# A change to a kernel

A Trainium2 kernel in raw Bass. Each change is traced through the code before it is run; then its result is given, and at the end why.

## The inputs

From the reference program:

~~~python
kernel_name = 'mk_recurrent_d2_jaxref_r4_14fd29'
~~~

The reference program's inputs, by name, type and shape:

~~~text
L0_attn_x: float32 [2, 2048, 256]
L0_attn_Wq: float32 [256, 256]
L0_attn_bq: float32 [256]
L0_attn_Wk: float32 [256, 256]
L0_attn_bk: float32 [256]
L0_attn_Wv: float32 [256, 256]
L0_attn_bv: float32 [256]
L0_attn_Wo: float32 [256, 256]
L0_attn_bo: float32 [256]
L0_attn_layerscale: float32 [256]
L0_ffn_router_weight: float32 [16, 256]
L0_ffn_e_bias: float32 [16]
L0_ffn_gate_w: float32 [16, 128, 256]
L0_ffn_up_w: float32 [16, 128, 256]
L0_ffn_down_w: float32 [16, 256, 128]
L0_ffn_sh_gate_w: float32 [256, 256]
L0_ffn_sh_up_w: float32 [256, 256]
L0_ffn_sh_down_w: float32 [256, 256]
L1_attn_k: float32 [2048, 256]
L1_attn_v: float32 [2048, 256]
L1_ffn_W1: float32 [1024, 256]
L1_ffn_b1: float32 [1024]
L1_ffn_W2: float32 [256, 1024]
L1_ffn_b2: float32 [256]
~~~

## The kernel

This version passes the check below. Parts that the changes do not touch are left out, as marked.

~~~python
from contextlib import ExitStack
import math
import concourse.bass as bass
from concourse import mybir
P = 128
D = 256
KC = D // P
B, S = 2, 2048
T = B * S
TT = T // P
G4 = 4
NCH = TT // G4
CW = G4 * P
E = 16
TOPK, GROUPS, GTOP = 4, 4, 2
ROUTE_SCALE = 2.5
EPG = E // GROUPS
NE = E + 2
IM = 128
NSLOT_T = TOPK * T // P + E
NSLOT = NSLOT_T * P
# ... lines 22 to 25 left out
EPS = 1e-5
# ... lines 27 to 45 left out
def build(nc, a, out):
    with ExitStack() as ctx:
# ... lines 48 to 56 left out
        yg_d = dram("yg_d", [NSLOT, D])
# ... lines 58 to 66 left out
        x_c, s0_c, xn_c, moe_c, x1_c, f_c = (chunks(v) for v in (x_rows, s0_d, xn_d, moe_d, x1_d, f_d))
        out_c = chunks(out.rearrange("b s d -> (b s) d"))
        xn_t, sh_t, moe_t = (v.rearrange("(n p) d -> n p d", p=P) for v in (xn_d, sh_d, moe_d))
# ... lines 70 to 74 left out
        reg_e = sb("reg_e", [P, NE * 512 + NE * D])
# ... lines 76 to 82 left out
        vb = vp
# ... lines 84 to 114 left out
        slot_i = sb("slot_i", [P, TOPK, TT], I32)
# ... lines 116 to 128 left out
        icol = sb("icol", [P, 4, TOPK], I32)
        xin = sb("xin", [P, 2, G4, D])
# ... lines 131 to 140 left out
        xn = reg_w[:, 0:2048].rearrange("p (b m d) -> p b m d", b=2, d=D)
# ... lines 142 to 148 left out
        cross_h = kb1[:, 2048:4096].rearrange("p (b t e) -> p b t e", b=4, e=E)
# ... lines 150 to 156 left out
        YR = 4
        yg = reg_e[:, 9216:9216 + YR * TOPK * D].rearrange("p (r k d) -> p r k d", r=YR, d=D)
        ysh = reg_e[:, 6144:6144 + YR * D].rearrange("p (r d) -> p r d", d=D)
        cres = reg_e[:, 8704:9216].rearrange("p (r d) -> p r d", d=D)
# ... lines 161 to 171 left out
        st_vb = reg_e[:, 9216:9216 + 4096].rearrange("p (n d) -> p n d", d=D)
# ... lines 173 to 192 left out
        bank = ([ctx.enter_context(nc.psum_tensor(f"bank{i}", [P, 512], F32)) for i in range(4)] +
                [sums[:, i * 512:(i + 1) * 512] for i in range(4)])
        s_bank, a_bank = bank[:4], bank[4:]
        x_all = reg_qk[:, :].rearrange("p (n m d) -> p n m d", m=G4, d=D)
        xn4 = [xn[:, 0, :, :], xn[:, 1, :, :], xin[:, 0, :, :], xin[:, 1, :, :]]
# ... lines 198 to 206 left out
        KN = NB // P // 2
# ... lines 208 to 212 left out
        def rows(ap):
            return ap.rearrange("(t p) d -> p t d", p=P)
# ... lines 215 to 220 left out
        def one(ap, n):
            return ap[bass.ds(n, 1)].rearrange("o p m d -> p (o m) d")
        SX = 2 * NCH
        def first_step(c):
            return isinstance(c, int) and c == 0
        def by(eng, n, m, body, head=0, pauses={}):
            for c in range(head):
                body(c, c % m, c // m, True)
            cuts = [head] + [c for c in pauses if c < n - m] + [n - m]
            for lo, hi in zip(cuts, cuts[1:]):
                if lo in pauses:
                    pauses[lo]()
                if hi > lo:
                    with eng.Fori(lo // m, hi // m) as g:
                        for i in range(m):
                            body(m * g + i, i, g, True)
            if n - m in pauses:
                pauses[n - m]()
            for i in range(m):
                body(n - m + i, i, n // m - 1, False)
        CR = 4
        def at(k):
            return k + 1 + CR
        def open_(eng, *sems):
            for q in sems:
                eng.sem_inc(q, CR)
        def gate(eng, waits):
            for q, count in waits:
                eng.wait_ge(q, count)
        ld = {n: sem("ld_" + n) for n in ("qk", "o_v", "rw", "gate_up", "down", "sh", "bank", "w12", "small", "vb")}
# ... lines 251 to 258 left out
        ex = {n: sem("ex_" + n) for n in ("turned", "hi", "lo")}
# ... lines 260 to 318 left out
        xn_st = [sem(f"xn_st{i}") for i in range(2)] + q4_st
        XN0 = 16 * (NCH // 4)
        ln = {n: sem("ln_" + n) for n in ("mv", "ve", "rs", "nmr", "xn", "mm", "hi", "lo")}
# ... lines 322 to 324 left out
        shx = {n: sem("shx_" + n) for n in ("gu", "sig", "t1", "h", "hi", "lo", "dn", "ev")}
        eo_ld = sem("eo_ld")
        pk_made = sem("pk_made")
        col_made, col_seen = sem("col_made"), sem("col_seen")
        rt_col = sem("rt_col")
        cross_made = sem("cross_made")
# ... lines 331 to 333 left out
        rex_st = [sem(f"rex_st{i}") for i in range(2)]
        zero_st = sem("zero_st")
        zero_src = sem("zero_src")
# ... lines 337 to 343 stand in the diff
        sh_ld, SH0 = xr_ld, 16 * (TT // 4)
        y_ld = [sem(f"y_ld{i}") for i in range(YR)]
        cb_step, cb_sig, cb_done = sem("cb_step"), sem("cb_sig"), sem("cb_done")
        cb_st = [sem(f"cb_st{i}") for i in range(2)]
        rt_sel, rt_cnt = sem("rt_sel"), sem("rt_cnt")
        q4 = {n: sem("q4_" + n) for n in ("m2", "x1", "mv", "ve", "rs", "nmr", "xn", "t1", "h1", "l1",
                                         "gm", "nn", "rn", "qs", "t2", "h2", "l2")}
        g_ld = [sem(f"g_ld{i}") for i in range(2)]
        q4_ld = [sem(f"q4_ld{i}") for i in range(2)]
        vb_hi, vb_lo = sem("vb_hi"), sem("vb_lo")
        mixes = []
        mx_first, mx_act, mx_hi, mx_lo, mx_second, mx_read, mx_evac = (
            sem("mx_" + n) for n in ("first", "act", "hi", "lo", "second", "read", "evac"))
        mx_st = [[sem(f"mx_st{n}{i}") for i in range(2)] for n in ("a", "f")]
        class Mix:
# ... lines 359 to 384 left out
            def ch(self, c):
                return self.c0 + c
            def st(self, g):
                return 16 * (self.s0 + g) + 16
        THREE = ((0, 0), (1, 0), (0, 1))
        at_mix = [Mix(S // CW, S // P,
# ... lines 391 to 407 left out
        end_x = [(ln["lo"], at(2 * NCH - 1)), (w_lo, WP_SLOT)]
        end_ex = [(ex["lo"], at(EX_JOBS - 1)), (ex["hi"], at(EX_JOBS - 1))]
        end_pj = [[(pj[n], at((b + 1) * (S // P) - 1)) for n in ("qlo", "vlo")] for b in range(B)]
        end_sc = [(q, 16 * TT) for q in xr_st]
        end_sh = [(shx["ev"], at(SX - 1)), (shx["lo"], at(SX - 1)), (rt_done, 1), (w_lo, W_SLOTS)]
        end_rt = [(rt_done, 2)]
        end_mo = [(rex["ev"], at(NSLOT_T // 2 - 1))] + [(q, 16 * (NSLOT_T // 4) + 16) for q in rex_st]
        end_late = [(tn_made, 2), (kn_step, 3 * KC)]
# ... lines 416 to 423 stand in the diff
        @block.sync
        def _(sp):
            def load(dst, src, name, **how):
                sp.dma_start(dst, src, **how).then_inc(ld[name], 16)
            for q in shx_st + rex_st + cb_st + [q for m in mx_st for q in m]:
                sp.sem_inc(q, 16)
            def load_x_all(c):
                sp.dma_start(x_all[:, c, :, :], x_c[c]).then_inc(x_ld[c], 16)
# ... lines 432 to 434 left out
            load(st_wq, rows(a["L0_attn_Wq"]), "qk")
            load(st_wk, rows(a["L0_attn_Wk"]), "qk")
            load(st_wo, rows(a["L0_attn_Wo"]), "o_v")
            load(st_wv, rows(a["L0_attn_Wv"]), "o_v")
            load_x_all(2)
            load(st_sg, rows(a["L0_ffn_sh_gate_w"]), "sh")
            load(st_su, rows(a["L0_ffn_sh_up_w"]), "sh")
            load(st_sd, rows(a["L0_ffn_sh_down_w"]), "sh")
            for c in range(3, NCH):
# ... lines 444 to 449 stand in the diff
                    load_small(bias3[r:r + 1, n * D:(n + 1) * D], row1(a[name]))
            load_small(bvf[:, :], a["L0_attn_bv"].rearrange("(t p) -> p t", p=P), allow_slow_non_contiguous=True)
            for dst, name in ((eb_b, "L0_ffn_e_bias"), (bo_b, "L0_attn_bo"), (ls_b, "L0_attn_layerscale"),
# ... lines 453 to 461 stand in the diff
                load(st_down[:, :, t, :], a["L0_ffn_down_w"][:, t * P:(t + 1) * P, :].rearrange("e h i -> h e i"),
                     "down")
# ... lines 464 to 474 left out
            def load_xr(c, i, g, more):
                if not first_step(g):
                    sp.wait_ge(xr_st[i], 16 * TOPK * g)
                sp.dma_start(xr[:, i, :], xn_t[bass.ds(c, 1)].rearrange("o p d -> p (o d)")).then_inc(xr_ld[i], 16)
# ... lines 479 to 492 left out
            def load_slots(c, r):
                sp.dma_start(xs[:, r, :, :], one(xg_p, c)).then_inc(rex_ld[r], 16)
# ... lines 495 to 513 left out
            def slots(c, i, g, more):
# ... lines 515 to 517 left out
                sp.dma_start(one(yg_p, c), yres[:, i % 2, :, :]).then_inc(rex_st[i % 2], 16)
# ... lines 519 to 522 left out
            def load_shared(c, i):
                sp.dma_start(ysh[:, i, :], sh_t[bass.ds(c, 1)].rearrange("o p d -> p (o d)")
                             ).then_inc(sh_ld[i], 16)
            for c in range(YR):
                load_shared(c, c)
            def load_parts(n, i):
                sp.dma_start(gin[i], one(moe_c, n)).then_inc(g_ld[i], 16)
                sp.dma_start(sin[i], one(s0_c, n)).then_inc(g_ld[i], 16)
            def load_x(n, i):
                sp.dma_start(xin[:, i, :, :], one(x_c, n)).then_inc(q4_ld[i], 16)
# ... lines 533 to 576 stand in the diff
                if c + 2 < NCH:
                    x1_out(c + 2)
                if c:
                    ff_store(c - 1, (c - 1) % 2, None, None)
            def load2(n, i):
                sp.dma_start(gl[i], one(f_c, n)).then_inc(bk_ld[i], 16)
                sp.dma_start(xl[i], one(x1_c, n)).then_inc(bk_ld[i], 16)
            sp.wait_ge(ff_mix.stored[0], ff_mix.st(NCH // 2))
# ... lines 585 to 593 left out
            def out_halves(c, i):
                for h in range(2):
                    sp.wait_ge(bk_mix.evac_done, at(bk_mix.ch(c)) + h)
                    sp.dma_start(out_c[c][:, 2 * h:2 * h + 2, :], fbuf[i][:, 2 * h:2 * h + 2, :]
                                 ).then_inc(bk_mix.stored[i], 16)
# ... lines 599 to 606 left out
            sp.wait_ge(bk_mix.stored[0], bk_mix.st(NCH // 2))
            sp.wait_ge(bk_mix.stored[1], bk_mix.st(NCH // 2) + 16)
        @block.gpsimd
        def _(pool):
            pool.memset(ident[:, :], 0.0).then_inc(ident_zero, 1)
            pool.wait_ge(ident_zero, 1)
            pool.affine_select(out=ident[:, :], in_=ident[:, :], compare_op=ALU.not_equal, fill=1.0, base=0,
                               pattern=[[-1, P]], channel_multiplier=1).then_inc(ready_id, 1)
# ... lines 615 to 617 left out
            pool.affine_select(out=before_h[:, :], in_=before_h[:, :], compare_op=ALU.is_ge, fill=0.0, base=-1,
                               pattern=[[1, P]], channel_multiplier=-1).then_inc(ready_id, 1)
            pool.memset(ones_h[:, :], 1.0).then_inc(ready_id, 1)
# ... lines 621 to 635 stand in the diff
                pool.tensor_tensor(sx_hT[1][:, c2, e % 2, :], sx_hh[:, e % 2, :], sx_hT[0][:, c2, e % 2, :],
                                   ALU.subtract).then_inc(shx["lo"], 1)
            by(pool, SX, 4, shared_lo)
            def scatter_row(c, k):
                at_slot = bass.IndirectOffsetOnAxis(ap=slot_i[:, k, c:c + 1], axis=0)
                pool.indirect_dma_start(out=xg_d, out_offset=at_slot, in_=xr[:, c % 4, :], in_offset=None
                                        ).then_inc(xr_st[c % 4], 16)
            beside = [0, 0] + [1 if t < 4 or t % 2 else 2 for t in range(2, S // P)]
            ROWS_BESIDE = sum(beside)
            def rows_beside(c):
                return range(sum(beside[:c]), sum(beside[:c + 1]))
            def scatter(c):
                pool.wait_ge(xr_ld[c % 4], 16 * (c // 4) + 16)
                pool.tensor_copy(icol[:, c % 4, :], slot_i[:, :, c]).then_inc(col_made, 1)
                pool.wait_ge(col_made, c - ROWS_BESIDE // TOPK + 1)
                pool.sem_inc(col_seen, 1)
                for k in range(TOPK):
                    at_slot = bass.IndirectOffsetOnAxis(ap=icol[:, c % 4, k:k + 1], axis=0)
                    pool.indirect_dma_start(out=xg_d, out_offset=at_slot, in_=xr[:, c % 4, :], in_offset=None
                                            ).then_inc(xr_st[c % 4], 16)
            def gather_row(c, k):
                at_slot = bass.IndirectOffsetOnAxis(ap=slot_i[:, k, c:c + 1], axis=0)
                pool.indirect_dma_start(out=yg[:, c % YR, k, :], out_offset=None, in_=yg_d, in_offset=at_slot
# ... lines 659 to 675 stand in the diff
                for k in range(KC):
                    src = st_k[:, k * KN:(k + 1) * KN, :]
                    pool.tensor_scalar(kn[0][k], src, K_S, None, ALU.mult).then_inc(kn_step, 1)
                    pool.wait_ge(kn_step, 3 * k + 1)
                    pool.tensor_scalar(src, src, K_S, None, ALU.mult).then_inc(kn_step, 1)
                    pool.wait_ge(kn_step, 3 * k + 2)
                    pool.tensor_tensor(kn[1][k], src, kn[0][k], ALU.subtract).then_inc(kn_step, 1)
# ... lines 683 to 702 left out
            for b in range(B):
# ... lines 704 to 707 left out
                def qk_rows(c, i, g, more):
# ... lines 709 to 712 left out
                    if b == 0 and c >= 2:
# ... lines 714 to 716 left out
                        for r in rows_beside(c):
                            if r % TOPK == 0:
                                pool.wait_ge(xr_ld[r // TOPK % 4], 16 * (r // TOPK // 4) + 16)
# ... lines 720 to 729 left out
            def row_powers(c):
                i = c % 2
                pool.wait_ge(q4["ve"], at(c))
                pool.wait_ge(q4["xn"], at(c - 2))
# ... lines 734 to 753 left out
        def _(pe):
# ... lines 755 to 758 left out
            def turn_weights(s):
                if s >= 3:
                    pe.wait_ge(w_lo, s - 2)
                if s == RW:
                    pe.wait_ge(ld["rw"], 16)
                    for k in range(KC):
                        mm = pe.transpose(w_bank(s)[:, k * E:(k + 1) * E], st_rw[:, k * P:(k + 1) * P], ident[0:E, 0:E])
                elif s < WP_SLOT:
                    need, blocks = jobs[s - 1][0:2]
                    pe.wait_ge(ld[need[0]], 16 * {"qk": 2, "o_v": 2, "sh": 3}[need[0]])
# ... lines 769 to 791 left out
            def route(c):
                pe.wait_ge(ln["lo"], at(2 * c + 1))
# ... lines 794 to 948 left out
            def turn_late(c, j):
# ... lines 950 to 953 left out
                flat, lo = (tern_flat, c * (8 * P)) if n == 0 else (kn_flat, ((c + 2) & 3) * (4 * 8 * P) + (n - 1) * 8 * P)
# ... lines 955 to 970 left out
            def attention_loop(m, tile_ready, rows_ready, beside):
                def second(c, j):
# ... lines 973 to 975 left out
                    if j == 0:
                        pe.wait_ge(m.evac_read, at(m.ch(c - 2)))
# ... lines 978 to 995 left out
            def mix(m, at_step=None, tile_ready=None, rows_ready=None, chunk_ready=None, sums_free=None, side=None,
                    head=2, ahead=None):
                def second(c, i, j):
                    k = m.step(c, j)
                    pe.wait_ge(m.lo_done, at(k))
                    if first_step(c) and rows_ready:
                        rows_ready(j)
                    if j == 0:
                        pe.wait_ge(m.evac_read, at(m.ch(c - 2)))
                        if sums_free:
                            sums_free(c)
                    for q in range(G4):
                        for n, (x, y) in enumerate(m.pass2):
                            part = (ah, al)[x]
                            mm = pe.matmul(a_bank[2 * i + q // 2][:, (q % 2) * D:(q % 2 + 1) * D],
                                           part[:, j % 4, q * P:(q + 1) * P], m.second(y, j),
                                           start=(j == 0 and n == 0 and q % 2 == 0),
                                           stop=(j == m.nt - 1 and n == len(m.pass2) - 1 and q % 2 == 1),
                                           skip_group_check=True)
                        if q == 1 and m is bk_mix and isinstance(c, int) and c == NCH - 1 and j == m.nt - 1:
                            mm.then_inc(m.second_done, 1)
                    mm.then_inc(m.second_done, 1)
                def chunk(c, i, g, more):
                    for j in range(m.nt):
                        if j + 2 < m.nt:
                            first(m, c, j + 2, tile_ready, chunk_ready)
                        elif more or i == 0:
                            first(m, c + 1, j + 2 - m.nt, tile_ready, chunk_ready)
                        elif ahead:
                            ahead(j + 2 - m.nt)
                        second(c, i, j)
                        if at_step:
                            at_step(m.nt * c + j)
                        if side:
                            side(c, i, j)
                by(pe, m.nch, 2, chunk, head=head)
# ... lines 1032 to 1034 left out
            for b in range(B):
# ... lines 1036 to 1067 left out
                if b == 0:
                    pe.wait_ge(mx_act, at(at_mix[0].step(S // CW - 1, S // P - 1)))
# ... lines 1070 to 1072 left out
            pe.wait_ge(mx_evac, at(at_mix[1].ch(S // CW - 2)))
            def rows_turned(c):
                pe.wait_ge(q4["l1"], at(2 * c + 1))
            def turn_x(c, b, ps):
                pe.wait_ge(q4["xn"], at(c))
                for m in range(2):
                    for k in range(KC):
                        mm = pe.transpose(ps[:, k * D + m * P:k * D + (m + 1) * P],
                                          xn_rows(c)[:, 2 * b + m, k * P:(k + 1) * P], ident[:, :])
                mm.then_inc(q4["t1"], 1)
# ... lines 1083 to 1089 left out
            def products_read(c):
                if c == 0:
                    pe.wait_ge(gram_lo, 1)
# ... lines 1093 to 1105 stand in the diff
                    elif c + 1 < NCH:
                        pe.wait_ge(q4["l1"], at(2 * (c + 1) + 1))
                    else:
                        pe.wait_ge(q4["l2"], at(2 * (c - 2) + 1))
                    turn_queries(c - 1, j // 2 - 2, s_bank[3])
                gram_products(c, i, j)
            def gram_products(c, i, j):
                if not 2 <= j < 2 + G4:
                    return
                t = j - 2
                if t == 0:
                    pe.wait_ge(mx_read, at(ff_mix.ch(c - 1)))
# ... lines 1118 to 1138 left out
            def beside_bank(c, i, j):
                if first_step(c) and j == 5:
                    pe.wait_ge(mx_read, at(ff_mix.ch(NCH - 1)))
# ... lines 1142 to 1162 left out
        def _(act):
# ... lines 1164 to 1190 left out
            def norm_x(c):
                i = c % 2
                act.wait_ge(ln["nmr"], at(c))
                if c >= 4:
                    act.wait_ge(ln["mm"], at(2 * (c - 4) + 1))
                    act.wait_ge(xn_st[c % 4], 16 * (c // 4))
                for m in range(G4):
                    ins = act.activation(xn4[c % 4][:, m, :], x_all[:, c, m, :], ACT.Identity,
                                         bias=nmr[:, i, m:m + 1], scale=rstd[:, i, m:m + 1])
                    if m % 2:
                        ins.then_inc(ln["xn"], 1)
# ... lines 1202 to 1255 left out
            def routed_experts():
                def rows_hi(c, i):
                    act.wait_ge(rex["xt"], at(c))
                    act.wait_ge(rex["gu"], at(c - 2))
                    copy(xgT[0][:, i, :, :], s_bank[2 + i][:, :].rearrange("p (k c) -> p k c", k=KC), X_S, rex["xh"])
# ... lines 1261 to 1280 left out
            def experts_sigmoid(t, r):
                act.wait_ge(cb_step, TOPK * (t + 1) + CR)
                act.wait_ge(cb_done, at(t - 2))
                act.activation(sgc[:, r, :], cres[:, r, :], ACT.Sigmoid).then_inc(cb_sig, 1)
# ... lines 1285 to 1297 left out
            def store_rows(b, c, i):
                act.wait_ge(mx_evac, at(at_mix[b].ch(c)))
                act.dma_start(one(s0_c, b * (S // CW) + c), at_rows[b][i]).then_inc(at_mix[b].stored[i], 16)
            def attend(m, c, j):
                k = m.step(c, j)
                act.wait_ge(m.first_done, at(k))
                act.wait_ge(m.lo_done, at(k - 2))
                act.activation(att[:, j % 2, :], m.s_ps(j)[0][:, :], m.func,
# ... lines 1306 to 1320 stand in the diff
                            attend(m, c, j)
                        if side:
                            side(c, j)
                by(act, m.nch, 2, chunk, head=m.nch - 2 if m is ff_mix else 2)
                if at_step:
                    for j in range(2 if store == 1 else 4):
                        at_step(m.nch, j)
            shared_expert()
            before = end_sh
            for b in range(B):
# ... lines 1331 to 1345 left out
                def rows_hi(t, i, g, more):
                    if more or i < 2:
                        values_hi(t + 2, i + 2)
                    if not more and i == 2:
                        attend(at_mix[b], 0, 0)
                    if more or i < 3:
                        norm_rows(t + 1, i + 1)
                    if b == 0 and first_step(t):
                        act.wait_ge(rt_done, 2)
                    act.wait_ge(pj["tr"], at(first_t + t))
                    copy(qkT[0][:, :, bass.ds(t * P, P)],
                         qk_ps(i, more)[:, :].rearrange("p (k c) -> p k c", k=2 * KC), X_S, pj["qhi"])
                    if not more and i == 2:
                        attend(at_mix[b], 0, 1)
# ... lines 1360 to 1370 left out
            def norm_x1(c):
                i = c % 2
                act.wait_ge(q4["nmr"], at(c))
                act.wait_ge(q4["nn"], at(2 * (c - 3) + 1))
                act.wait_ge(q4["qs"], at(c - 3))
                for m in range(G4):
                    ins = act.activation(xn_rows(c)[:, m, :], xin[:, i, m, :], ACT.Identity, bias=nmr[:, i, m:m + 1],
                                         scale=rstd[:, i, m:m + 1])
                ins.then_inc(q4["xn"], 1)
            def half_cols(c, b):
                return slice(c * CW + b * D, c * CW + (b + 1) * D)
            def rows_hi(c, b, ps):
                act.wait_ge(q4["t1"], at(2 * c + b))
                copy(xT[0][:, :, half_cols(c, b)], ps[:, :].rearrange("p (k c) -> p k c", k=KC), 1.0, q4["h1"])
            def scale_queries(c):
# ... lines 1386 to 1388 left out
                for m in range(G4):
                    ins = act.activation(qs[:, m, :], xn_rows(c)[:, m, :], ACT.Copy, scale=rn2[:, i, m:m + 1])
                ins.then_inc(q4["qs"], 1)
            def queries_hi(c, b, ps):
                act.wait_ge(q4["t2"], at(2 * c + b))
                copy(qsT[0][:, :, half_cols(c, b)], ps[:, :].rearrange("p (k c) -> p k c", k=KC), 1.0, q4["h2"])
            def bank_hi(c):
                act.wait_ge(ld["vb"], 16)
                copy(vb[0][:, c * VB_N:(c + 1) * VB_N, :], st_vb[:, c * VB_N:(c + 1) * VB_N, :], K_S, vb_hi)
            def ff_rows(c):
                i = c % 2
                act.wait_ge(mx_second, at(ff_mix.step(c, FF // P - 1)))
                act.wait_ge(ff_mix.stored[i], ff_mix.st(c // 2))
                for h in range(2):
# ... lines 1403 to 1406 left out
                act.wait_ge(mx_read, at(ff_mix.ch(c)))
                act.sem_inc(mx_evac, 1)
# ... lines 1409 to 1420 stand in the diff
                    bank_hi(c)
                elif j == 6 and c:
# ... lines 1423 to 1434 stand in the diff
            attend(bk_mix, 0, 0)
            queries_hi(NCH - 2, 1, s_bank[3])
# ... lines 1437 to 1439 left out
            def last_queries_hi(c, j):
                if first_step(c) and j in (9, 10):
# ... lines 1442 to 1448 left out
        def _(dve):
# ... lines 1450 to 1466 left out
            dve.tensor_reduce(same_e[:, :], ident[:, :].rearrange("p (t e) -> p e t", e=E), AXX, ALU.add
                              ).then_inc(cross_made, 1)
            dve.wait_ge(cross_made, 1)
            dve.tensor_copy(same_eh[:, :], same_e[:, :]).then_inc(cross_made, 1)
            dve.tensor_copy(cross_h.rearrange("p b t e -> p (b t) e"),
                            spread(same_e[:, :].rearrange("p (o e) -> p o e", o=1), 1, 4 * TT)).then_inc(cross_made, 1)
# ... lines 1473 to 1494 left out
            def value_bias():
                dve.wait_ge(ld["small"], 16 * 10)
                for t in range(KC):
                    dve.tensor_scalar(bvt[:, t, :], onesf[:, 0:33], bvf[:, t:t + 1], WQK_S, ALU.mult, ALU.mult
                                      ).then_inc(bv_step, 1)
                dve.wait_ge(bv_step, 2)
# ... lines 1501 to 1518 stand in the diff
                low(dst[1][:, :, cols], banks[b][:, :].rearrange("p (k c) -> p k c", k=KC), scale,
                    dst[0][:, :, cols], done)
            def shifts(c, i, q, per=1):
                dve.wait_ge(q["rs"], at(c))
                dve.wait_ge(q["xn"], at(per * (c - 1) - 1))
# ... lines 1524 to 1543 stand in the diff
                count[0] += 1
                ins.then_inc(rt_step, 1)
                dve.wait_ge(rt_step, count[0])
            def beats(vals, n, beat, xs):
                bt = beat[:, :, :].rearrange("p t (x y) -> p t x y", x=n)
                for x in xs:
                    for lo_, hi_, op in ((0, x, ALU.is_ge), (x + 1, n, ALU.is_gt)):
# ... lines 1551 to 1554 left out
            def routing():
# ... lines 1556 to 1592 left out
                dve.tensor_scalar(sel_h[:, :], erank, TOPK - 0.5, None, ALU.is_lt).then_inc(rt_sel, 1)
# ... lines 1594 to 1641 left out
                dve.tensor_copy(slot_i[:, :, :], slot_f.rearrange("p (k t) -> p k t", k=TOPK)).then_inc(rt_done, 1)
# ... lines 1643 to 1708 left out
            def experts_silu(t, r):
                dve.wait_ge(cb_sig, at(t))
                dve.tensor_tensor(cres[:, r, :], cres[:, r, :], sgc[:, r, :], ALU.mult).then_inc(cb_done, 1)
            def combine(c, j):
# ... lines 1713 to 1719 left out
                dve.wait_ge(y_ld[y], 16 * TOPK * turn + 16 * TOPK)
                dve.wait_ge(cb_st[r], 16 * pair + 16)
                acc = ysh[:, y, :]
                for k in range(TOPK):
                    last = k == TOPK - 1
                    dve.scalar_tensor_tensor(
                        out=cres[:, r, :] if last else acc, in0=yg[:, y, k, :],
                        scalar=w4[:, k, bass.ds(t, 1)], in1=acc, op0=ALU.mult, op1=ALU.add).then_inc(cb_step, 1)
                    if not last:
                        dve.wait_ge(cb_step, TOPK * t + k + 1 + CR)
# ... lines 1730 to 1737 left out
            def mix(m, evac, at_chunk=None, at_step=None, ahead_of_last=None, side=None, bias=None):
                def split(c, j):
                    split_step(m, c, j)
                def chunk(c, i, g, more):
                    for j in range(2, m.nt):
                        if j == 3 and bias:
                            bias(c, i, g)
                        if j == 7 and at_chunk:
                            at_chunk(c, i, g)
                        split(c, j)
                        if at_step:
                            at_step(c, j)
                        if side:
                            side(c, j)
                    if more or i == 0:
                        for j in range(2):
                            split(c + 1, j)
                            if at_step:
                                at_step(c + 1, j)
                            if side:
                                side(c + 1, j)
                    if ahead_of_last and not more and i == 1:
                        ahead_of_last()
                    if evac:
                        dve.wait_ge(m.second_done, at(m.step(c, m.nt - 1)))
                        dve.wait_ge(m.stored[i], m.st(g))
                        evac(m, c, i)
                for j in range(2):
                    if m is ff_mix:
                        split(0, j)
                        side(0, j)
                    if at_step:
                        at_step(0, j)
                by(dve, m.nch, 2, chunk, head=m.nch - 2 if m is ff_mix else 2 if side or at_step is expert_lo else 0)
# ... lines 1772 to 1779 left out
            def expert_lo(c, j):
                k = S // P * c + j
                n = EX_AT.get(k - 2)
                if n is not None:
                    hi, lo = ex_job(n)[2]
# ... lines 1785 to 1794 left out
            def evac_attention(m, c, i):
# ... lines 1796 to 1801 left out
                dve.wait_ge(m.evac_read, at(m.ch(c)))
# ... lines 1803 to 1805 left out
                ins.then_inc(m.evac_done, 1)
            def add_up(c, ms=range(G4)):
                i = c % 2
                dve.wait_ge(q4["m2"], at(c))
                dve.wait_ge(q4_ld[i], 16 * (c // 2) + 16)
                rows_ = slice(ms[0], ms[-1] + 1)
                ins = dve.tensor_tensor(xin[:, i, rows_, :], xin[:, i, rows_, :], gin[i][:, rows_, :], ALU.add)
                if G4 - 1 in ms:
                    ins.then_inc(q4["x1"], 1)
            def row_stats(c, ms=range(G4)):
                i = c % 2
                dve.wait_ge(q4["x1"], at(c))
                for m in ms:
                    dve.bn_stats(stat[:, i, m, :], xin[:, i, m, :])
            def row_moments2(c):
                i = c % 2
                dve.drain()
                for m in range(G4):
                    ins = dve.bn_aggr(mv[:, i, m, :], stat[:, i, m, :])
                ins.then_inc(q4["mv"], 1)
# ... lines 1826 to 1850 stand in the diff
                first_t = b * (S // P)
                gate(dve, before)
                if b == 1:
                    gate(dve, end_late)
                def row_moments(t, i):
                    dve.wait_ge(pj["mm"], at(first_t + t))
                    dve.wait_ge(pj["qkn"], at(first_t + t - 2))
                    moments(lambda m: s_bank[i % 4][:, m * D:(m + 1) * D], 2, i % 2, first_t + t, pj, EPS * QK_PS * QK_PS)
# ... lines 1859 to 1881 left out
                by(dve, S // P, 4, rows_lo)
                gate(dve, end_pj[b])
                if b == 0:
                    dve.wait_ge(zero_st, 16 * ZERO_DMAS)
# ... lines 1886 to 1892 stand in the diff
                    before = []
            def rows_lo2(c, b, ps):
                cols = slice(c * CW + b * D, c * CW + (b + 1) * D)
                dve.wait_ge(q4["h1"], at(2 * c + b))
                low(xT[1][:, :, cols], ps[:, :].rearrange("p (k c) -> p k c", k=KC), 1.0, xT[0][:, :, cols], q4["l1"])
            def queries_lo(c, b, ps):
                cols = slice(c * CW + b * D, c * CW + (b + 1) * D)
# ... lines 1900 to 1912 left out
            def bank_lo(c):
                dve.wait_ge(vb_hi, at(c))
                low(vb[1][:, c * VB_N:(c + 1) * VB_N, :], st_vb[:, c * VB_N:(c + 1) * VB_N, :], K_S,
                    vb[0][:, c * VB_N:(c + 1) * VB_N, :], vb_lo)
# ... lines 1917 to 1924 stand in the diff
                    if j == 0:
                        add_up(c + 2)
                    elif j in (1, 3):
                        row_stats(c + 2, range(j - 1, j + 1))
                    elif j == 4:
                        row_moments2(c + 2)
                    elif j == 6:
                        shifts(c + 2, c % 2, q4)
                if j in (5, 7):
# ... lines 1934 to 1952 stand in the diff
            split_step(bk_mix, 0, 1)
            def last_queries_lo(c, j):
                if first_step(c) and j in (10, 11):
                    queries_lo(NCH - 1, j - 10, a_bank[j - 8])
            def add_bias2(c, i, g):
                dve.wait_ge(bk_ld[i], X0 + 32 * g + 32)
                dve.tensor_tensor(gl[i], gl[i], spread(b2_b[:, :].rearrange("p (o d) -> p o d", o=1), 1, G4), ALU.add
# ... lines 1960 to 1964 left out
            def evac_bank(m, c, i):
                dve.wait_ge(bk_silu, at(c))
                if isinstance(c, int) and c == NCH - 1:
                    for h in range(2):
# ... lines 1969 to 1973 left out
                        dve.wait_ge(m.evac_read, at(m.ch(c)) + h)
                        dve.tensor_tensor(fbuf[i][:, m2, :], gl[i][:, m2, :], xl[i][:, m2, :], ALU.add
                                          ).then_inc(m.evac_done, 1)
# ... lines 1977 to 1982 left out
                dve.wait_ge(m.evac_read, at(m.ch(c)))
                dve.tensor_tensor(fbuf[i], gl[i], xl[i], ALU.add).then_inc(m.evac_done, 1)
# ... lines 1985 to 2004 left out
~~~

## The check

Each version is built for the chip and then run in the instruction-level simulator with its race detector on. The run must end, and the outputs must be finite and agree with the reference within bounds. A version can fail by a data race, a semaphore race, a deadlock, NaN or inf, wrong values, a read of memory that it has not written, or a refusal by the build. The simulator fills memory that was never written with NaN and refuses most reads of bytes that still belong to an earlier tile.

## Change 1, to the kernel above

~~~diff
--- before.py
+++ after.py
@@ -337,7 +337,7 @@
         ZN = 2048
         ZERO_DMAS = NSLOT * D // P // ZN
         at_rows = [[zeros[:, i * 1024:(i + 1) * 1024].rearrange("p (m d) -> p m d", d=D) for i in range(2)],
-                   [xin[:, i, :, :] for i in range(2)]]
+                   [reg_e[:, lo:lo + 1024].rearrange("p (m d) -> p m d", d=D) for lo in (4608, 7168)]]
         xg_flat = xg_d.rearrange("(p r) d -> p (r d)", p=P)
         xr_ld = [sem(f"xr_ld{i}") for i in range(4)]
         xr_st = [sem(f"xr_st{i}") for i in range(4)]
@@ -416,8 +416,6 @@
         VB_N = NB // P // NCH
         def qk_ps(i, more):
             return s_bank[3] if i == 3 and not more else a_bank[i % 2]
-        def x_steps(c):
-            return (2, 4) if c == 0 else (0, 2)
         gram_ps = sums[:, 0:1024].rearrange("p (k c) -> p k c", k=KC)[:, :, 0:D]
         def end_mix(m):
             return [(m.evac_done, at(m.ch(m.nch - 1)))] + [(q, m.st(m.nch // 2)) for q in m.stored]
@@ -444,6 +442,11 @@
                 load_x_all(c)
             def load_small(dst, src, **how):
                 sp.dma_start(dst, src, **how).then_inc(ld["small"], 16)
+            def rows_away(c):
+                sp.wait_ge(ln["xn"], at(2 * c + 1))
+                sp.dma_start(xn_c[c], xn4[c % 4]).then_inc(xn_st[c % 4], 16)
+            for c in range(2):
+                rows_away(c)
             sp.wait_ge(consts, 1)
             for n, name in enumerate(("L0_attn_bq", "L0_attn_bk")):
                 for r in (0, 32):
@@ -453,9 +456,8 @@
                               (b2_b, "L1_ffn_b2")):
                 load_small(dst[:, :], spread(row1(a[name]), 0, P))
             load_small(b1c[:, :], a["L1_ffn_b1"].rearrange("(t p) -> p t", p=P), allow_slow_non_contiguous=True)
-            for c in range(NCH):
-                sp.wait_ge(ln["xn"], at(2 * c + 1))
-                sp.dma_start(xn_c[c], xn4[c % 4]).then_inc(xn_st[c % 4], 16)
+            for c in range(2, NCH):
+                rows_away(c)
             load(st_gate, a["L0_ffn_gate_w"].rearrange("e i d -> i e d"), "gate_up")
             load(st_up, a["L0_ffn_up_w"].rearrange("e i d -> i e d"), "gate_up")
             for t in range(KC):
@@ -533,44 +535,39 @@
             def first_parts():
                 for i in range(2):
                     sp.wait_ge(cb_st[i], 16 * G4 + 16)
-                for i in range(2):
-                    load_parts(i, i)
-            def first_x(i):
-                sp.wait_ge(at_mix[1].stored[i], at_mix[1].st(S // CW // 2))
-                load_x(i, i)
-            def combined(c, i, g, more):
-                if isinstance(c, int) and c == TT - 1:
-                    first_x(1)
-                sp.wait_ge(cb_done, at(c))
-                sp.dma_start(moe_t[bass.ds(c, 1)].rearrange("o p d -> p (o d)"), cres[:, i % 2, :]
-                             ).then_inc(cb_st[i % 2], 16)
-                if more:
-                    load_shared(c + YR, i)
-            by(sp, TT, YR, combined, pauses={3 * YR: first_parts})
-            sp.dma_start(st_vb, rows(a["L1_attn_v"])).then_inc(ld["vb"], 16)
-            for i in range(2):
-                sp.wait_ge(cb_st[i], 16 * (TT // 2) + 16)
-            gate(sp, end_mix(at_mix[1]))
-            def store_mix(m, dst_c, base, res):
-                def store(c, i, g, more):
-                    sp.wait_ge(m.evac_done, at(m.ch(c)))
-                    sp.dma_start(one(dst_c, base + c), res(i)).then_inc(m.stored[i], 16)
-                return store
+                load_parts(0, 0)
             def x1_out(c):
                 i = c % 2
                 sp.wait_ge(q4["x1"], at(c))
                 sp.dma_start(one(x1_c, c), xin[:, i, :, :]).then_inc(q4_st[i], 16)
                 if c + 2 < NCH:
                     load_parts(c + 2, i)
+            pieces = {2 * YR: first_parts, 3 * YR: lambda: load_x(0, 0), 4 * YR: lambda: load_parts(1, 1),
+                      5 * YR: lambda: load_x(1, 1), 6 * YR: lambda: x1_out(0)}
+            def combined(c, i, g, more):
+                sp.wait_ge(cb_done, at(c))
+                sp.dma_start(moe_t[bass.ds(c, 1)].rearrange("o p d -> p (o d)"), cres[:, i % 2, :]
+                             ).then_inc(cb_st[i % 2], 16)
+                if more:
+                    load_shared(c + YR, i)
+            by(sp, TT, YR, combined, pauses=pieces)
+            def store_mix(m, dst_c, base, res):
+                def store(c, i, g, more):
+                    sp.wait_ge(m.evac_done, at(m.ch(c)))
+                    sp.dma_start(one(dst_c, base + c), res(i)).then_inc(m.stored[i], 16)
+                return store
             def next_x(c):
                 i = c % 2
                 sp.wait_ge(q4["xn"], at(c - 2))
                 sp.wait_ge(q4_st[i], XN0 + 16 * (c // 2))
                 load_x(c, i)
             ff_store = store_mix(ff_mix, f_c, 0, lambda i: ff_out[i])
-            x1_out(0)
             next_x(2)
             x1_out(1)
+            sp.dma_start(st_vb, rows(a["L1_attn_v"])).then_inc(ld["vb"], 16)
+            for i in range(2):
+                sp.wait_ge(cb_st[i], 16 * (TT // 2) + 16)
+            gate(sp, end_mix(at_mix[1]))
             for c in range(NCH):
                 if c + 3 < NCH:
                     next_x(c + 3)
@@ -621,15 +618,16 @@
             pool.iota(tile_no[:, :], pattern=[[P, 2]], base=0, channel_multiplier=1).then_inc(ready_id, 1)
             pool.wait_ge(ready_id, 5)
             pool.memset(zeros, 0.0).then_inc(zero_src, 1)
-            pool.wait_ge(cross_made, 3)
-            pool.affine_select(out=cross_h, in_=cross_h, compare_op=ALU.is_ge, fill=0.0, base=-1,
-                               pattern=[[-P, 4], [E, TT], [0, E]], channel_multiplier=-1).then_inc(cross_made, 1)
             open_(pool, shx["lo"], ln["rs"], q4["m2"], q4["rs"], q4["rn"], pj["rs"])
             def ln_rows(c, i, g, more):
                 pool.wait_ge(ln["ve"], at(c))
                 pool.wait_ge(ln["xn"], at(2 * (c - 2) + 1))
                 pool.tensor_tensor(rstd[:, i, :], ve[:, i, :], mhalf[:, :], ALU.pow).then_inc(ln["rs"], 1)
             by(pool, NCH, 2, ln_rows)
+            pool.wait_ge(cross_made, 3)
+            pool.wait_ge(ln["lo"], at(2 * NCH - 1))
+            pool.affine_select(out=cross_h, in_=cross_h, compare_op=ALU.is_ge, fill=0.0, base=-1,
+                               pattern=[[-P, 4], [E, TT], [0, E]], channel_multiplier=-1).then_inc(cross_made, 1)
             def shared_lo(s, e, g, more):
                 c2 = e // 2
                 pool.wait_ge(shx["hi"], at(s))
@@ -659,17 +657,8 @@
                                         ).then_inc(y_ld[c % YR], 16)
             def gather(c):
                 pool.wait_ge(cb_step, TOPK * (c - YR + 1) + CR)
-                if c % 2:
-                    for k in range(TOPK):
-                        gather_row(c, k)
-                    return
-                pool.tensor_copy(icol[:, c % 4, :], slot_i[:, :, c]).then_inc(col_made, 1)
-                pool.wait_ge(col_made, TT - ROWS_BESIDE // TOPK + c // 2 - YR // 2 + 1)
-                pool.sem_inc(col_seen, 1)
                 for k in range(TOPK):
-                    at_slot = bass.IndirectOffsetOnAxis(ap=icol[:, c % 4, k:k + 1], axis=0)
-                    pool.indirect_dma_start(out=yg[:, c % YR, k, :], out_offset=None, in_=yg_d, in_offset=at_slot
-                                            ).then_inc(y_ld[c % YR], 16)
+                    gather_row(c, k)
             def second_round():
                 gate(pool, end_mix(at_mix[0]))
                 pool.wait_ge(ld["bank"], 16 * 8)
@@ -1093,13 +1082,12 @@
                 else:
                     pe.wait_ge(q4["nn"], at(2 * (c - 1) + 1))
             def beside_ff(c, i, j):
-                turns = x_steps(c)
-                if j in turns and c + 1 < NCH:
-                    if j == turns[1]:
+                if j in (0, 2) and c + 1 < NCH:
+                    if j:
                         pe.wait_ge(q4["l1"], at(2 * (c + 1)))
                     else:
                         pe.wait_ge(q4["l1"] if c < 2 else q4["l2"], at(1 if c < 2 else 2 * (c - 2) + 1))
-                    turn_x(c + 1, turns.index(j), s_bank[3])
+                    turn_x(c + 1, j // 2, s_bank[3])
                 if j in (4, 6) and c:
                     if j == 6:
                         pe.wait_ge(q4["l2"], at(2 * (c - 1)))
@@ -1306,15 +1294,11 @@
                                bias=m.bias(j) if m.bias else 0.0, scale=m.scale).then_inc(m.act_done, 1)
             def mix(m, at_chunk=None, store=None, at_step=None, side=None):
                 def chunk(c, i, g, more):
-                    last_att = store == 1 and c == m.nch - 1
                     for j in range(m.nt):
                         if j == 6 and at_chunk:
                             at_chunk(c, i, g)
-                        if j == (4 if last_att else 6) and store is not None and not first_step(c):
+                        if j == 6 and store is not None and not first_step(c):
                             store_rows(store, c - 1, 1 - i)
-                        if j == 7 and last_att:
-                            act.wait_ge(m.stored[0], m.st(m.nch // 2))
-                            act.dma_start(xin[:, 0, :, :], x_c[0]).then_inc(q4_ld[0], 16)
                         if at_step:
                             at_step(c, j)
                         if m is ff_mix or not first_step(c) or j >= 2:
@@ -1409,12 +1393,10 @@
             def side(c, j):
                 if j == 0 and c > 1:
                     queries_hi(c - 2, 1, s_bank[3])
-                elif j == 0 and c == 0:
-                    norm_x1(1)
                 elif j == 1 and c:
                     ff_rows(c - 1)
-                elif j - 2 in x_steps(c) and c + 1 < NCH:
-                    rows_hi(c + 1, x_steps(c).index(j - 2), s_bank[3])
+                elif j in (2, 4) and c + 1 < NCH:
+                    rows_hi(c + 1, j // 2 - 1, s_bank[3])
                 elif j == 3 and c:
                     scale_queries(c - 1)
                 elif j == 5:
@@ -1423,12 +1405,15 @@
                     queries_hi(c - 1, 0, s_bank[3])
                 elif j == 7 and c + 2 < NCH:
                     norm_x1(c + 2)
+            act.wait_ge(at_mix[1].stored[0], at_mix[1].st(S // CW // 2))
             norm_x1(0)
             store_rows(1, S // CW - 1, 1)
             for b in range(2):
                 rows_hi(0, b, s_bank[2 + b])
             sigmoid_step(S // CW, 2)
             act.activation(thr[:, 0:1], onesf[:, 0:1], ACT.Gelu)
+            act.wait_ge(at_mix[1].stored[1], at_mix[1].st(S // CW // 2))
+            norm_x1(1)
             act.wait_ge(gram_mm, 1)
             copy(gram[0][:, :, :], gram_ps, GRAM_S / (K_S * K_S), gram_hi)
             mix(ff_mix, side=side)
@@ -1501,18 +1486,20 @@
                 dve.tensor_copy(bvc[0][:, :, :], bvt[:, :, :]).then_inc(bv_step, 1)
                 dve.wait_ge(bv_step, 3)
                 low(bvc[1][:, :, :], bvt[:, :, :], 1.0, bvc[0][:, :, :], bv_step)
-            def moments(src, n, i, c, q, eps):
+            def moments(src, n, i, c, q, eps, between=None):
                 for m in range(n):
                     dve.bn_stats(stat[:, i, m, :], src(m))
+                if between:
+                    between()
                 dve.drain()
                 for m in range(n):
                     ins = dve.bn_aggr(mv[:, i, m, :], stat[:, i, m, :])
                 ins.then_inc(q["mv"], 1)
                 dve.wait_ge(q["mv"], at(c))
                 dve.tensor_scalar(ve[:, i, 0:n], mv[:, i, 0:n, 1], eps, None, ALU.add).then_inc(q["ve"], 1)
-            def x_moments(c):
+            def x_moments(c, between=None):
                 dve.wait_ge(x_ld[c], 16)
-                moments(lambda m: x_all[:, c, m, :], G4, c % 2, c, ln, EPS)
+                moments(lambda m: x_all[:, c, m, :], G4, c % 2, c, ln, EPS, between)
             def low_of(c, i, b, banks, dst, scale, his, done):
                 dve.wait_ge(his, at(2 * c + b))
                 cols = bass.ds(c * CW + b * D, D)
@@ -1524,20 +1511,21 @@
                 dve.scalar_tensor_tensor(out=nmr[:, i, :], in0=mv[:, i, :, 0], scalar=-1.0, in1=rstd[:, i, :],
                                          op0=ALU.mult, op1=ALU.mult).then_inc(q["nmr"], 1)
             x_moments(0)
-            x_moments(1)
-            shifts(0, 0, ln, 2)
+            x_moments(1, lambda: shifts(0, 0, ln, 2))
+            shifts(1, 1, ln, 2)
+            x_moments(2)
             for c in range(NCH):
                 i = c % 2
-                if c < NCH - 1:
-                    shifts(c + 1, 1 - i, ln, 2)
-                if c < NCH - 2:
-                    x_moments(c + 2)
                 for b in range(2):
                     low_of(c, i, b, s_bank[2 * i:2 * i + 2], xT, X_S, ln["hi"], ln["lo"])
+                    if b == 0 and c < NCH - 2:
+                        shifts(c + 2, i, ln, 2)
                 if c == 4:
                     value_bias()
                 for s in slots_of[c]:
                     weights_lo(s)
+                if c < NCH - 3:
+                    x_moments(c + 3)
             gate(dve, end_x)
             count = [0]
             def step(ins):
@@ -1826,25 +1814,31 @@
                 dve.wait_ge(q4["mv"], at(c))
                 dve.tensor_scalar(ve[:, i, :], mv[:, i, :, 1], EPS, 1.0 / (X_S * X_S), ALU.add, ALU.mult
                                   ).then_inc(q4["ve"], 1)
-            def gated_rows(c, m):
+            def gated_row(c, m):
                 dve.wait_ge(g_ld[c], 32)
                 ins = dve.tensor_tensor(gin[c][:, m, :], gin[c][:, m, :], sin[c][:, m, :], ALU.mult)
                 if m == G4 - 1:
                     ins.then_inc(q4["m2"], 1)
+            first_rows = ([lambda m=m: gated_row(0, m) for m in range(G4)] +
+                          [lambda m=m: add_up(0, [m]) for m in range(G4)] +
+                          [lambda m=m: row_stats(0, [m]) for m in range(G4)] +
+                          [lambda m=m: gated_row(1, m) for m in range(G4)] +
+                          [lambda m=m: add_up(1, [m]) for m in range(G4)])
+            ROWS_AT = {S // P + 8 + 2 * n: n for n in range(len(first_rows))}
             def combine_and_first_rows(c, j):
-                if (c, j) == (S // CW - 1, S // P - 1):
+                if isinstance(c, int) and S // P * c + j == S // CW * (S // P) - 1:
                     return
                 combine(c, j)
-                if c == S // CW - 2 and j % 2 == 0:
-                    gated_rows(j // 2 // G4, j // 2 % G4)
-                elif c == S // CW - 1 and j in (10, 12):
-                    add_up(0, range(j - 10, j - 8))
-                elif c == S // CW - 1 and j == 14:
-                    row_stats(0, range(2))
-            def first_moments():
-                row_stats(0, range(2, G4))
-                row_moments2(0)
-                shifts(0, 0, q4)
+                if isinstance(c, int) and S // P * c + j in ROWS_AT:
+                    n = ROWS_AT[S // P * c + j]
+                    first_rows[n]()
+                    if n == 11:
+                        row_moments2(0)
+                    elif n == 18:
+                        shifts(0, 0, q4)
+            def second_moments():
+                row_stats(1)
+                row_moments2(1)
             shared_expert()
             before = end_sh
             for b in range(B):
@@ -1886,7 +1880,7 @@
                 if b == 0:
                     mix(at_mix[b], evac_attention, at_step=expert_lo, ahead_of_last=first_slot)
                 else:
-                    mix(at_mix[b], evac_attention, at_step=combine_and_first_rows, ahead_of_last=first_moments)
+                    mix(at_mix[b], evac_attention, at_step=combine_and_first_rows, ahead_of_last=second_moments)
                 before = end_mix(at_mix[b])
                 if b == 0:
                     routed_experts()
@@ -1917,8 +1911,8 @@
             def side(c, j):
                 if j == 0 and c > 1:
                     queries_lo(c - 2, 1, s_bank[3])
-                if j - 2 in x_steps(c) and c + 1 < NCH:
-                    rows_lo2(c + 1, x_steps(c).index(j - 2), s_bank[3])
+                if j in (2, 4) and c + 1 < NCH:
+                    rows_lo2(c + 1, j // 2 - 1, s_bank[3])
                 if j == 6 and c:
                     queries_lo(c - 1, 0, s_bank[3])
                 if c + 2 < NCH:
@@ -1934,19 +1928,16 @@
                     norms(c, j // 2 - 2)
                 if j == 7:
                     bank_lo(c)
+            shifts(1, 1, q4)
             combine(S // CW - 1, S // P - 1)
             for b in range(2):
                 rows_lo2(0, b, s_bank[2 + b])
             experts_silu(TT - 1, (TT - 1) % 2)
-            add_up(1)
-            row_stats(1)
-            row_moments2(1)
             dve.wait_ge(gram_hi, 1)
             low(gram[1][:, :, :], gram_ps, GRAM_S / (K_S * K_S), gram[0][:, :, :], gram_lo)
             gate(dve, before)
             for i in range(2):
                 dve.wait_ge(cb_st[i], 16 * (TT // 2) + 16)
-            shifts(1, 1, q4)
             mix(ff_mix, None, side=side)
             split_step(bk_mix, 0, 0)
             queries_lo(NCH - 2, 1, s_bank[3])
~~~

### Trace

1. The hunks in order.
- `at_rows[1]` moves from `xin` to `reg_e` 4608..5632 and 7168..8192.
- `x_steps` goes.
- SP: `rows_away(0..1)` moves ahead of `consts` and the small loads.
- SP: `first_parts`, x loads and `x1_out(0)` become pauses at 8, 12, 16, 20, 24. `st_vb` and the gates come later.
- Pool: the `cross_h` select moves after `ln_rows` and waits `ln["lo"]`. `gather` uses only `slot_i`.
- PE: turns of x at j 0 and 2.
- ACT: early store and x load removed. `norm_x1(0)` and `norm_x1(1)` wait on `at_mix[1].stored`.
- DVE: layer-norm order changes, `ROWS_AT` replaces the tests on `(c, j)`, and `second_moments` and `shifts(1, 1, q4)` move. `side` uses j 2 and 4.

2. Placement of `at_rows[1]`. `ysh` is 6144..7168, `cres` 8704..9216, `yg` 9216..13312, and `reg_e` has 18*512 + 18*256 = 13824 columns. The ranges 4608..5632 and 7168..8192 miss all three. Other views of `reg_e` (`gin`, `sin`, `xn_rows`) are left out. The new ACT waits on `stored[0]` and `stored[1]` stand before `norm_x1(0)` and `norm_x1(1)`. Chunks 0 and 2 are stored before the first wait, and chunks 1 and 3 before the second, so both counts are reachable.

3. Layer norm on DVE. Does an early shift wait on itself? `x_moments(1, ...)` runs `shifts(0, 0, ln, 2)`, which needs `rs` at(0). Pool makes it from `ve` of 0, already sent, with `xn` at(-3) = 2 covered by the opening 4. `shifts(1)` needs `xn` at(-1) = 4, also open. `x_moments(2)` overwrites `mv` slot 0 after `shifts(0)` read it. In the loop, `shifts(2)` follows the low of half 0 and waits `xn` at(1), which is `norm_x(0)`. The last trips stop at `c < NCH - 2` and `c < NCH - 3`, so moments reach 7 and shifts reach 7. No cycle shows here.

4. SP early rows. `rows_away(1)` waits `ln["xn"]` at(3), fed by x loads issued earlier. `value_bias`, the small-load user, stands at c == 4. It closes. On Pool, `cross_made` needs `ln["lo"]` at(15), which DVE gives before `gate(dve, end_x)`. Its readers are in left-out lines.

5. SP pauses. `by(sp, 32, 4, ...)` gives cuts 0, 8, 12, 16, 20, 24, 28. At 8, each `cb_st` has 16 + 4*16 = 80, and `first_parts` waits for 16*4+16 = 80. Rows 0..7 of `moe_d` have then landed, enough for parts 0 and 1. Does `x1_out(0)` at 24 read rows 8..11 unordered? It follows `cb_done` at(23). `combine` 23 waited `cb_st[1]` for 16*11+16, and 22 did the same for even rows, so stores through 21 landed. The DMA page of the Trainium skill makes the full increment the proof of landing, and this chain passes through it. `next_x(2)` waits `q4_st[0]` for 32+16 = 48, given by `x1_out(0)`. It closes.

6. `gather`: `slot_i` was complete at `rt_done`, and the odd rows already used `gather_row`. The dropped `icol` path leaves `scatter`'s `col_made` counts alone, since those count scatters only. Any other reader of `col_seen` is left out.

7. `ROWS_AT` is {24 + 2n} for n 0..19, so keys run 24..62. n 0..3 is `gated_row(0, m)`; n 4..7 is `add_up(0, [m])`; n 8..11 is stats; n 12..15 is `gated_row(1, m)`; n 16..19 is `add_up(1, [m])`. The guard is `isinstance(c, int)`. Which steps have an int c?

8. DVE's mix calls `by(dve, m.nch, 2, chunk, head=... 2 if side or at_step is expert_lo else 0)`. For `at_mix[1]` there is no `side` and `at_step` is `combine_and_first_rows`, so head = 0. With nch = 4 the cuts are [0, 2], and chunks 0 and 1 run inside `eng.Fori(0, 1)` with c = `m * g + i`. The opening calls cover 0 and 1 as ints. The loop body then covers steps 2..33, because chunk 1 also calls `at_step(c + 1, 0..1)`. Ints resume at chunk 2, steps 34..63.

9. If g is a loop value, keys 24, 26, 28, 30 and 32 fail `isinstance`, so n 0..4 are never emitted. The first entry emitted is n = 5 at step 34, `add_up(0, [1])`, which does `dve.wait_ge(q4["m2"], at(0))`, that is 5. `q4["m2"]` was opened to 4. Its next increment is `gated_row(0, 3)` at step 30, not emitted. The other printed one is `gated_row(1, 3)` at step 54, behind the wait on the same engine. DVE would stop there for ever, since nothing else printed increments `m2`.

10. Can a one-trip `Fori` give a plain int? The earlier text tested `c == S // CW - 2` and needed j = 0 of chunk 2, which only the loop body calls. That it passed suggests the comparison held there, by an int or by an expression that compares by value. An expression would still fail `isinstance`. Against an int stands the head rule: `expert_lo` looks up `EX_AT.get(k - 2)` with the same 4 chunks and is given head 2, which removes the one-trip loop. That special case would be needless if g were an int. `first_step` has the same guard. `Fori` itself is not printed.

11. The tail. `second_moments` gives `ve` 1 and Pool gives `rs` 1. `shifts(1, 1, q4)` waits `xn` at(0), from ACT's `norm_x1(0)`, whose `nmr` comes at n 18, step 60. ACT's last sigmoids before it need only combines already made. No cycle if all of `ROWS_AT` runs. For x turns at j 0 and 2, PE, ACT and DVE agree on `s_bank[3]`: turns 0, 2; copies 2, 4; lows 2, 4.

12. Weighing. Most moved waits and counts close. The one place that does not is the `isinstance(c, int)` guard over steps 24..32, which head = 0 puts inside the DVE loop. With a loop-valued c, DVE waits for `m2` = 5 with 4 present, on every schedule. Only a one-trip `Fori` that yields an int would save it, and the head rule speaks against that. The forecast is a deadlock, with real doubt from step 10.

Verdict before the run: it deadlocks (chance of passing: 42 in 100).

### Result

The version passed the check.

## Why change 1 passed

A near version failed with a semaphore race:

~~~text
SemaphoreRace: Activation (I-13458) waits for semaphore $109 ld_vb >= 16, which can be met by SP (I-674) (incremented it to 16) and also by SP (I-683) (incremented it to 32): on hardware the wait may pass after either.
~~~

From that version to this one:

~~~diff
--- before.py
+++ after.py
@@ -552,7 +552,4 @@
                     load_shared(c + YR, i)
             by(sp, TT, YR, combined, pauses=pieces)
-            def load_vb(c):
-                sp.dma_start(st_vb[:, c * VB_N:(c + 1) * VB_N, :], rows(a["L1_attn_v"])[:, c * VB_N:(c + 1) * VB_N, :]
-                             ).then_inc(ld["vb"], 16)
             def store_mix(m, dst_c, base, res):
                 def store(c, i, g, more):
@@ -568,5 +565,5 @@
             next_x(2)
             x1_out(1)
-            load_vb(0)
+            sp.dma_start(st_vb, rows(a["L1_attn_v"])).then_inc(ld["vb"], 16)
             for i in range(2):
                 sp.wait_ge(cb_st[i], 16 * (TT // 2) + 16)
@@ -575,6 +572,4 @@
                 if c + 3 < NCH:
                     next_x(c + 3)
-                if c + 1 < NCH:
-                    load_vb(c + 1)
                 if c + 2 < NCH:
                     x1_out(c + 2)
@@ -1383,5 +1378,5 @@
                 copy(qsT[0][:, :, half_cols(c, b)], ps[:, :].rearrange("p (k c) -> p k c", k=KC), 1.0, q4["h2"])
             def bank_hi(c):
-                act.wait_ge(ld["vb"], 16 * (c + 1))
+                act.wait_ge(ld["vb"], 16)
                 copy(vb[0][:, c * VB_N:(c + 1) * VB_N, :], st_vb[:, c * VB_N:(c + 1) * VB_N, :], K_S, vb_hi)
             def ff_rows(c):
~~~

The easiest place to break is the load of `st_vb`. It must come after the last `combine` has read `yg`, since both start at `reg_e` column 9216, and `bank_hi` must know that its rows have landed. `by(sp, TT, YR, combined, pauses=pieces)` ends with SP waiting `cb_done` for row 31. The single `sp.dma_start(st_vb, rows(a["L1_attn_v"])).then_inc(ld["vb"], 16)` comes after it. It is the only printed increment of `ld["vb"]`, so `act.wait_ge(ld["vb"], 16)` can be met by that transfer alone.

The near version cut the load into pieces, each adding 16 to the same semaphore. `bank_hi` waited `16 * (c + 1)`. The message names the first of these waits: `ld_vb >= 16` could be met by I-674 or by I-683, since none of SP's waits between the two orders the second transfer after the first one's increment or after ACT's wait. The deciding rule is the checker's, from the message. The Trainium skill's DMA page gives the chip side: two DMAs in flight on one semaphore can fill a count before the earlier has fully landed.

The move of `at_rows[1]` out of `xin` lets `load_x(0, 0)` run at row 12. `reg_e` 4608..5632 and 7168..8192 miss `ysh`, `cres` and `yg`, and ACT waits for `stored[0]` before `norm_x1(0)` and for `stored[1]` before `norm_x1(1)`.

The trace in hindsight. Steps 8 to 10 went wrong. They took `c` in the one-trip `Fori(0, 1)` to be a loop value that fails `isinstance(c, int)`, so that `gated_row(0, m)` was never emitted. The run shows otherwise: a missing increment would have left DVE waiting for `m2`. Likely a one-trip `Fori` hands plain numbers to its body.

The printed evidence was the removed test `if c == S // CW - 2 and j % 2 == 0`. Its j = 0 case is reached only through `at_step(c + 1, j)` from chunk 1, inside that same one-trip loop, and the passing kernel needed it to gate row 0 of chunk 0. Step 10 saw this, then gave more weight to the `head=2` for `expert_lo`, which proves nothing about `at_mix[1]`.

Step 1 names the moved `st_vb` load, but no step checked its order behind `cb_done` or the count on `ld["vb"]`. Step 5 left out that `x1_out(0)` at row 24 waits for `add_up(0, [3])` at step 38. Step 11 misread the wait in `shifts(1, 1, q4)`: with `per=1` it is `at(per * (c - 1) - 1)` = at(-1), that is 4, and not at(0), so it does not wait for `norm_x1(0)`. The remaining counts in steps 2, 5 and 7 hold.

To carry over. When a DMA load is moved or cut into pieces, check that each wait on its semaphore can be met by one set of transfers only. When a new guard tests whether a loop index is a plain number, look for a test in the passing code that already depends on the same index in the same loop.
